# A change to a kernel

A Trainium2 kernel in raw Bass. Each change is traced through the code before it is run; then its result is given, and at the end why.

## The inputs

From the reference program:

~~~python
kernel_name = 'mk_gps_d2_gnn_r16_1dc33a'
~~~

The reference program's inputs, by name, type and shape:

~~~text
x: float32 [3125, 256]
src: int32 [50000]
dst: int32 [50000]
edge_attr_4: float32 [50000, 4]
edge_attr_8: float32 [50000, 8]
node_vec1: float32 [3125, 1]
L0_gnn_W1: float32 [256, 256]
L0_gnn_b1: float32 [256]
L0_gnn_W2: float32 [256, 256]
L0_gnn_b2: float32 [256]
L0_gnn_W_ih: float32 [768, 256]
L0_gnn_b_ih: float32 [768]
L0_gnn_W_hh: float32 [768, 256]
L0_gnn_b_hh: float32 [768]
L0_mix_wq: float32 [256, 256]
L0_mix_bq: float32 [256]
L0_mix_wk: float32 [256, 256]
L0_mix_bk: float32 [256]
L0_mix_wv: float32 [256, 256]
L0_mix_bv: float32 [256]
L0_mix_wo: float32 [256, 256]
L0_mix_bo: float32 [256]
L0_ffn_router_w1: float32 [256, 128]
L0_ffn_router_b1: float32 [128]
L0_ffn_router_w2: float32 [128, 6]
L0_ffn_router_b2: float32 [6]
L0_ffn_expert_w1: float32 [6, 256, 256]
L0_ffn_expert_b1: float32 [6, 256]
L0_ffn_expert_w2: float32 [6, 256, 256]
L0_ffn_expert_b2: float32 [6, 256]
L0_ffn_expert_w3: float32 [6, 256, 256]
L0_ffn_expert_b3: float32 [6, 256]
L1_gnn_W_sc0: float32 [64, 64]
L1_gnn_W_sc1: float32 [64, 64]
L1_gnn_W_lin1_0: float32 [64, 64]
L1_gnn_W_lin1_1: float32 [64, 64]
L1_gnn_fc_w0: float32 [8, 64]
L1_gnn_fc_w1: float32 [64, 256]
L1_gnn_W_lin2_0: float32 [128, 64]
L1_gnn_W_lin2_1: float32 [128, 64]
L1_mix_w_qkv: float32 [256, 1536]
L1_mix_w_out: float32 [512, 256]
L1_mix_b_out: float32 [256]
L1_ffn_router_w: float32 [8, 256]
L1_ffn_w1: float32 [8, 682, 256]
L1_ffn_w2: float32 [8, 256, 682]
L1_ffn_w3: float32 [8, 682, 256]
~~~

## The kernel

This version passes the check below. Parts that the changes do not touch are left out, as marked.

~~~python
from contextlib import ExitStack
import numpy as np
import concourse.bass as bass
from concourse import mybir
F32 = mybir.dt.float32
F32R = mybir.dt.float32r
BF16 = mybir.dt.bfloat16
I16 = mybir.dt.int16
F16 = mybir.dt.float16
I32 = mybir.dt.int32
U32 = mybir.dt.uint32
ALU = mybir.AluOpType
ACT = mybir.ActivationFunctionType
AX = mybir.AxisListType.X
N, D = 3125, 256
RT, NT = 128, 25
GT, NG = 5, 5
GC = RT * GT
MC, NM = 400, 8
NP = RT * NT
LASTROWS = N - RT * (NT - 1)
KD = D // 128
E, EC = 50000, 128
NCH = 392
UC = 4
NU = NCH // UC
# ... lines 27 to 33 stand in the diff
NW_COLS = NP + W
SPB = 125
KT = -(-N // SPB)
# ... lines 37 to 43 stand in the diff
PAD = 8
NCP = NCH + PAD
# ... lines 46 to 49 left out
HB = 5
GW, NGG = 448, 7
PARTS = 2
# ... lines 53 to 57 left out
SOON = (NGG - 1) * GW // RT
# ... lines 59 to 61 left out
E0, E1, HID1 = 6, 8, 682
# ... lines 63 to 69 left out
MUL = 64
NEG = -1e30
START = 16
# ... lines 73 to 76 left out
def build(nc, A, out, debug=None):
    top = ExitStack()
    names = [0]
    held = []
    def sems(*wanted):
        got = [nc.alloc_semaphore(name=n) for n in wanted]
        engines = (nc.gpsimd, nc.sync, nc.scalar, nc.vector, nc.tensor)
        for n, (sem, name) in enumerate(zip(got, wanted)):
            if "gathered" not in name:
                engines[n % len(engines)].sem_inc(sem, START)
        nc.all_engine_barrier()
        held.extend(got)
        return got
    def phase(f, *args):
        f(nc, *args)
        if held:
            nc.clear_and_free_semaphores(held)
            held.clear()
            nc.all_engine_barrier()
    def sb(ctx, name, shape, dt=F32):
        names[0] += 1
        return ctx.enter_context(nc.sbuf_tensor(f"{name}_{names[0]}", shape, dt))
    with top:
        x_rows = sb(top, "x_rows", [RT, NT, D])
        ident = sb(top, "ident", [128, 128])
# ... lines 102 to 106 left out
        eps_t = sb(top, "eps_t", [128, 1])
        crowded_t = sb(top, "crowded_t", [1, 1], I32)
        bank = [top.enter_context(nc.psum_tensor(f"bank{k}", [128, 512], F32)) for k in range(8)]
        h_dram = nc.dram_tensor("h_dram", (NP, D), F32).ap()
        base_dram = nc.dram_tensor("base_dram", (NU,), F32).ap()
        span_dram = nc.dram_tensor("span_dram", (NU,), F32).ap()
        a_dram = nc.dram_tensor("a_dram", (128, KT, NDT * DW), BF16).ap()
        deg_dram = nc.dram_tensor("deg_dram", (NP,), F32).ap()
        chunk_dram = [nc.dram_tensor(f"chunk_{e}_dram", (NCH,), F32).ap() for e in ("lo", "hi")]
# ... lines 116 to 118 left out
        ea8_dram = nc.dram_tensor("ea8_dram", (2 * 8, NCH * EC), F32).ap()
        hid_dram = nc.dram_tensor("hid_dram", (NIT, PARTS, 128, UE), F32).ap()
# ... lines 121 to 123 left out
        a_stored = [nc.alloc_semaphore(name=f"a_stored_{b}") for b in range(2)]
        att_in = nc.alloc_semaphore(name="a0_att_in")
        ctx_stat = top.enter_context(ExitStack())
        mean_var = sb(ctx_stat, "mean_var", [RT, NT, 2])
        ctx_carry = ExitStack()
        wkv = sb(ctx_carry, "wkv1", [128, KD, 2 * INNER])
        stat = sb(ctx_carry, "stat", [RT, NT, 6])
        std = sb(ctx_carry, "std", [RT, NT])
        rstd = sb(ctx_carry, "rstd", [RT, NT])
        carried = wkv[:, :, :].rearrange("p k n -> p (k n)")
        att_w = [carried[:, a:b].rearrange("p (k n) -> p k n", k=KD) for a, b in ((0, 1024), (1024, 1536), (1536, 2048))]
        with ExitStack() as ctx:
# ... lines 136 to 138 left out
            iota_at = sb(ctx, "iota_at", [EC, HALVES * KT * DH], F16)
# ... lines 140 to 148 stand in the diff
                for b in range(2):
                    sp.wait_ge(a_stored[b], (len(SETS) + 1 - b) // 2 * 16)
# ... lines 151 to 161 left out
            phase(gated_graph_by_edges, A, sems, sb, bank, tables, nf, h_dram, crowded_t)
            ctx_w.close()
            gates = sb(ctx, "gates", [RT, NT, 8])
# ... lines 165 to 173 stand in the diff
            xt = sb(ctx, "xt", [128, KD, NP])
# ... lines 175 to 179 left out
            rel = sb(ctx, "rel", [EC, NCH])
            base = sb(ctx, "base", [1, NU], I32)
            ea4 = sb(ctx, "ea4", [EC, NCH, 4])
            hid = sb(ctx, "hid", [128, HIDS, UE], F32R)
# ... lines 184 to 207 left out
def store_rows(nc, sems, x_rows, out):
    stored, = sems("out_stored")
    with nc.Block() as block:
        @block.sync
        def _(sp):
            sp.dma_start(out[0:RT * (NT - 1), :].rearrange("(t p) d -> p t d", p=RT),
                         x_rows[:, 0:NT - 1, :]).then_inc(stored, 16)
# ... lines 215 to 228 stand in the diff
        dst_f = sb(ctx, "dst_f", [EC, NCH])
# ... lines 230 to 255 left out
        first = sb(ctx, "first", [NRANGE, 1])
# ... lines 257 to 285 stand in the diff
                sp.wait_ge(ends_done, START + 2)
                for k in range(2):
                    sp.dma_start(chunk_dram[k].rearrange("(u c) -> u c", u=NU), ends[:, k, :]).then_inc(chunks_out, 16)
# ... lines 289 to 305 left out
            def _(pool):
# ... lines 307 to 315 left out
                nc.gpsimd.iota(iota_at_i[:, :].rearrange("p (h k c) -> p h k c", h=HALVES, k=KT),
                               pattern=[[DH * KT, HALVES], [1, KT], [KT, DH]], base=0, channel_multiplier=0).then_inc(iota_done, 1)
                nc.gpsimd.memset(ident[:, :], 0.0).then_inc(ident_zero, 1)
# ... lines 319 to 327 stand in the diff
                def then(ins):
                    ins.then_inc(step, 1)
# ... lines 330 to 392 left out
def norm_and_attention(nc, A, sems, sb, bank, x_rows, ident, mean_var, rstd, att_w, att_in, nf, gate_w, columns_stored,
# ... lines 394 to 403 left out
    HALF = 3 * D // 2
# ... lines 405 to 413 left out
    with ExitStack() as ctx:
        raw = [sb(ctx, f"raw{m}", [128, KD, 3 * D]) for m in range(2)]
# ... lines 416 to 426 left out
        zeros = sb(ctx, "zeros", [1, 512])
# ... lines 428 to 447 left out
        with nc.Block() as block:
# ... lines 449 to 720 left out
            def _(act):
# ... lines 722 to 762 left out
                for s in range(NT + 1):
                    g, j = divmod(s, QG)
                    if j < KD and g + 1 < NQ:
# ... lines 766 to 781 stand in the diff
    with ExitStack() as ctx:
        edge_rel = sb(ctx, "edge_rel", [EC, RELS, NCP])
# ... lines 784 to 795 stand in the diff
            eng.reg_mov(turns, 0)
            fetch(eng, at, 0)
            return at, turns, first, past
# ... lines 799 to 812 left out
        with nc.Block() as block:
            @block.sync
# ... lines 815 to 856 stand in the diff
                def marks(t, slot, u):
# ... lines 858 to 880 left out
            def _(pe):
# ... lines 882 to 889 left out
                for t in range(NDT):
# ... lines 891 to 895 left out
                    fetch(pe, at, t + 1)
                    with pe.Fori(first + 2, past, 2) as u:
                        v, slot = more_slot(pe, turns)
# ... lines 899 to 909 stand in the diff
                more = act.alloc_register("a_more_act")
                def relative(t):
                    nc.scalar.activation(edge_rel[:, t % RELS, :], edge_at[:, :], ACT.Identity, bias=tile_at[:, t:t + 1], scale=1.0)\
# ... lines 913 to 915 left out
                for n, (start, tiles) in enumerate(sets):
                    for t in range(start, start + tiles):
# ... lines 918 to 924 left out
                        for h in range(HALVES):
                            at = (t - start) * DW + h * DH
                            nc.scalar.activation(a_cols[n % 2][:, :, at:at + DH],
                                                 bank[(t % 2) * HALVES + h][:, 0:HW].rearrange("p (k c) -> p k c", k=KT),
# ... lines 929 to 942 stand in the diff
def gated_graph(nc, sems, sb, bank, nf, gate_w, a_dram, deg_dram, crowded_t):
# ... lines 944 to 964 left out
        a_cols = [sb(ctx, f"a_cols{b}", [128, HB, GW], BF16) for b in range(3)]
# ... lines 966 to 986 left out
            def _(pool):
                crowded = pool.value_load(crowded_t[0:1, 0:1], min_val=0, max_val=1)
                with pool.If(crowded < 1):
                    for n in range(GR):
                        cols = slice(n % NGG * GW, (n % NGG + 1) * GW)
                        pool.wait_ge(nf_high, START + n + 1)
                        nc.gpsimd.tensor_tensor(nf_g[1][:, :, :], nf[:, :, cols], nf_g[0][:, :, :], ALU.subtract).then_inc(nf_low, 1)
# ... lines 994 to 1163 left out
def gated_graph_by_edges(nc, A, sems, sb, bank, tables, nf, h_dram, crowded_t):
    RT, GT, NG, GC = 100, 4, 8, 400
# ... lines 1166 to 1173 left out
    with ExitStack() as ctx:
# ... lines 1175 to 1184 left out
        rel = sb(ctx, "rel", [EC, NCH])
        base = sb(ctx, "base", [1, NU], I32)
        idx = sb(ctx, "idx", [EC, 2, UC], I32)
        rows = [sb(ctx, f"rows{j}", [EC, D]) for j in range(ITC)]
# ... lines 1189 to 1207 left out
        with nc.Block() as block:
# ... lines 1209 to 1378 left out
            def _(act):
                crowded = act.value_load(crowded_t[0:1, 0:1], min_val=0, max_val=1)
                with act.If(crowded > 0):
                    act.wait_ge(w_in, START + 16 * 8)
                    act.wait_ge(bias_done, START + 1)
                    with act.Fori(0, STEPS) as s:
# ... lines 1385 to 1391 left out
                        with act.Fori(0, NG) as g:
                            for f in range(KD):
# ... lines 1394 to 1400 left out
                                nc.scalar.activation(n_t[:, f, :], t_t[:, f, :], ACT.Tanh,
                                                     bias=bih[:, 2 * KD + f:2 * KD + f + 1], scale=1.0).then_inc(n_done, 1)
# ... lines 1403 to 1413 stand in the diff
    with ExitStack() as ctx:
# ... lines 1415 to 1418 left out
        stat = sb(ctx, "stat", [RT, NT, 6])
        mean_var = sb(ctx, "mean_var", [RT, NT, 2])
        std = sb(ctx, "std", [RT, NT])
        rstd = sb(ctx, "rstd", [RT, NT])
        shift = sb(ctx, "shift", [RT, NT])
# ... lines 1424 to 1429 left out
        at = sb(ctx, "at", [RT, NT, 8], U32)
        at_f = sb(ctx, "at_f", [RT, NT, 8])
        wt = sb(ctx, "wt", [RT, NT, 2])
# ... lines 1433 to 1438 stand in the diff
            def _(sp):
                sp.dma_start(w1[:, :, :], A["L0_ffn_router_w1"].rearrange("(k p) n -> p k n", p=128)).then_inc(w_in, 16)
                sp.dma_start(w2[:, :], A["rw2_0"]).then_inc(w_in, 16)
                sp.dma_start(b1[:, :], A["L0_ffn_router_b1"].rearrange("(p o) -> p o", o=1)).then_inc(w_in, 16)
                sp.wait_ge(b2_zero, START + 1)
                sp.dma_start(b2[:, 0:count], A["L0_ffn_router_b2"].rearrange("(o n) -> o n", o=1).broadcast_to((RT, count)))\
# ... lines 1445 to 1454 stand in the diff
                    for t in range(a, b):
                        pe.wait_ge(added, START + t - 2)
# ... lines 1457 to 1532 left out
            def _(dve):
# ... lines 1534 to 1588 left out
                nc.vector.tensor_tensor(gates[:, :, :], gates[:, :, :], wt[:, :, 0:1].broadcast_to((RT, NT, 8)), ALU.mult)
# ... lines 1590 to 1602 stand in the diff
    WKV_AT = 2 * E0
    CENTRE_AT = 4 * E0
    with ExitStack() as ctx:
        mean = sb(ctx, "mean", [128, KD * 2 * HEADS1])
        w = [sb(ctx, f"ew{m}", [128, NM, KD, D], F32R) for m in range(PARTS)]
        b1 = sb(ctx, "eb1", [128, E0, KD])
        b2 = sb(ctx, "eb2", [128, E0, KD])
# ... lines 1610 to 1616 stand in the diff
        h1_r = sb(ctx, "h1_r", [128, KD, GW])
        h2_r = sb(ctx, "h2_r", [128, KD, GW])
# ... lines 1619 to 1625 stand in the diff
            g, step = divmod(i - 7, E0)
# ... lines 1627 to 1629 left out
            tiles = list(range(first, ready_tiles(g)))
            return tiles[step:step + 1] if g < NGG - 1 else (tiles if step == 0 else [])
        with nc.Block() as block:
            @block.sync
            def _(sp):
# ... lines 1635 to 1638 left out
                def gate_load(i):
                    g, e = divmod(i, E0)
                    cols = slice(g * GW, (g + 1) * GW)
                    if e == 0:
                        sp.wait_ge(l3_mm, START + (g - 2) * E0 + 1)
# ... lines 1644 to 1649 stand in the diff
                    sp.dma_start(b3_raw[r * E0:(r + 1) * E0, :], A["L0_ffn_expert_b3"]).then_inc(const_in, 16)
# ... lines 1651 to 1656 left out
                    weights(m)
# ... lines 1658 to 1675 stand in the diff
                    ins = nc.tensor.transpose(p_x[e // 4][0:NT, e % 4 * 128:e % 4 * 128 + RT], gates[:, :, e], ident[0:RT, 0:RT])
# ... lines 1677 to 1697 left out
                def layer3(i):
# ... lines 1699 to 1707 left out
                    for f in range(KD):
                        ins = product(p_y, f, 3 * e + 2, h2, i, False, e == E0 - 1)
# ... lines 1710 to 1719 stand in the diff
                    for t in turns(i):
                        pe.wait_ge(y_out, START + (i - 1) // E0 * KD)
# ... lines 1722 to 1731 stand in the diff
                    if m < NM:
                        act.wait_ge(raw_in[m % 4], m // 4 * 16 + 16)
# ... lines 1734 to 1747 left out
                def hidden2(i):
                    e = i % E0
                    for f in range(KD):
                        act.wait_ge(h2_mm, START + i * KD + f + 1)
# ... lines 1752 to 1757 stand in the diff
                    for f in range(KD):
                        nc.scalar.activation(xt[:, f, g * GW:(g + 1) * GW], p_y[f][:, 0:GW], ACT.Copy).then_inc(y_out, 1)
# ... lines 1760 to 1765 left out
                for i in range(NI + 1):
                    g, e = divmod(i, E0)
                    if g == 0:
                        for m in range(3 * i + 4, 3 * i + 7):
# ... lines 1770 to 1777 stand in the diff
                          .then_inc(std_done, 1)
                    if e == 2 and g + 1 < NGG:
# ... lines 1780 to 1785 stand in the diff
                    dve.wait_ge(x_high, START + g + 1)
                    nc.vector.tensor_tensor(x_p[1][:, g % 2, :, :], xt[:, :, g * GW:(g + 1) * GW], x_p[0][:, g % 2, :, :], ALU.subtract)\
# ... lines 1788 to 1833 left out
                for i in range(NI + 2):
# ... lines 1835 to 1839 left out
                    if e == 2 and g + 1 < NGG:
# ... lines 1841 to 1847 stand in the diff
                        centre(i - CENTRE_AT)
                    if i == NI:
# ... lines 1850 to 1853 left out
     std_done, r_done, rr_done, v_done, h_done, h_stored_0, h_stored_1, d_mm, dots_mm, c_done, fw_split) = sems(*("m_" + s for s in (
         "w_in edge_in const stat aggr late_std late_rstd normed turned copied k_mm v_mm h_mm k sq var std r rr v h h_stored_0 h_stored_1 "
         "d_mm dots_mm c fw_split").split()))
# ... lines 1857 to 1860 left out
    acc_e, rel, base, ea4, hid, fw1, wsc, wl2, z, bout = edge_w
# ... lines 1862 to 1865 left out
    PIECES = 20
# ... lines 1867 to 1871 left out
        zeros = sb(ctx, "zeros", [1, 512])
# ... lines 1873 to 1879 left out
        eps_t = sb(ctx, "eps", [RT, 1])
        p_k, p_v, p_h, p_x, acc = bank[0:2], bank[2:5], bank[5], bank[6], bank[7]
# ... lines 1882 to 1904 left out
            def _(pool):
                nc.gpsimd.memset(zeros[:, :], 0.0).then_inc(const_done, 1)
                nc.gpsimd.memset(xt[:, :, N:NP], 0.0).then_inc(const_done, 1)
                nc.gpsimd.memset(eps_t[:, :], EPS).then_inc(const_done, 1)
                nc.gpsimd.memset(dots[:, :, :], 0.0).then_inc(const_done, 1)
                for n in range(PIECES):
                    pool.wait_ge(d_mm, START + n + 3)
                    q, c = divmod(n, PIECES // 4)
                    nc.gpsimd.memset(acc_e[:, q, c * PIECE:(c + 1) * PIECE], 0.0)
# ... lines 1914 to 2078 left out
    acc, rel, base, ea4, hid, fw1, wsc, wl2, z, bout = edge_w
# ... lines 2080 to 2083 left out
        rows = [sb(ctx, f"rows{j}", [EC, D]) for j in range(ITC)]
# ... lines 2085 to 2089 left out
        stat = sb(ctx, "stat", [RT, NT, 6])
# ... lines 2091 to 2105 left out
            def _(sp):
                per_round = (NCH,)
                rounds, regs = begin(sp, "sp", per_round)
                with sp.Fori(0, rounds) as r:
                    chunks, = at_round(sp, regs, per_round)
                    for q in range(NU):
                        pair, u = divmod(q, 2)
                        sp.wait_ge(w_mm, chunks + max(q - HIDS + 1, 0) * UC)
                        for m in range(PARTS):
                            sp.dma_start(hid[m * MUL:(m + 1) * MUL, q % HIDS, :].bitcast(F32),
                                         hid_dram[pair, m, u * MUL:(u + 1) * MUL, :]).then_inc(hid_in[q % HIDS], 16)
                    next_round(sp, regs, per_round)
# ... lines 2118 to 2357 left out
     top_done, count_mm, marked, used) = sems(*("k_" + s for s in (
         "w_route std rstd normed turned copied lg_mm first_out rows_out weight weight_out iota step exp top count_mm marked used").split()))
    SETS = 4
    with ExitStack() as ctx:
        std = sb(ctx, "std", [RT, NT])
        rstd = sb(ctx, "rstd", [RT, NT])
        xn = sb(ctx, "xn", [RT, NT - GT, D])
        xt = sb(ctx, "xt", [128, 2, KD, RT])
# ... lines 2366 to 2370 left out
        at = sb(ctx, "at", [RT, NT, 8], U32)
# ... lines 2372 to 2385 left out
        both = sb(ctx, "both", [RT, NT, 8])
        sums = [sb(ctx, f"sums{c}", [RT, NT, 8]) for c in range(2)]
        before = sb(ctx, "before", [RT, RT])
# ... lines 2389 to 2414 left out
        p_x, p_lg, p_before, p_all, p_id = bank[0:2], bank[2], bank[3], bank[4], bank[5]
# ... lines 2416 to 2418 left out
            def _(sp):
                sp.dma_start(w1[:, :, :], A["rw1"].rearrange("(k p) n -> p k n", p=128)).then_inc(w_route, 16)
                load_experts(sp, A, w13, w2, w_in)
                sp.wait_ge(weight_done, START + 2)
                sp.dma_start(xn_dram[:, D:XW].rearrange("(t p) d -> p t d", p=RT), weight[:, :, :]).then_inc(weight_out, 16)
                sp.wait_ge(weight_out, START + 16)
            @block.gpsimd
            def _(pool):
                nc.gpsimd.iota(iota8_i[:, :], pattern=[[1, 8]], base=0, channel_multiplier=0)
                nc.gpsimd.iota(block_i[:, :], pattern=[[1, NBLK]], base=0, channel_multiplier=0)
                nc.gpsimd.iota(place_i[:, :], pattern=[[1, 128]], base=0, channel_multiplier=0)
                nc.gpsimd.iota(row_i[:, :], pattern=[[0, 1]], base=0, channel_multiplier=1)
                nc.gpsimd.iota(dump_i[:, :], pattern=[[128, NBLK]], base=NP * TOP, channel_multiplier=1)
                nc.gpsimd.memset(ones[:, :], 1.0).then_inc(iota_done, 1)
                pool.wait_ge(iota_done, START + 1)
                nc.gpsimd.affine_select(out=valid[:, :], in_=ones[:, 0:1], compare_op=ALU.is_ge, fill=0.0,
                                        base=LASTROWS - 1, pattern=[[0, 1]], channel_multiplier=-1)
                nc.gpsimd.affine_select(out=before[:, :], in_=ones[:, :], compare_op=ALU.is_gt, fill=0.0,
                                        base=0, pattern=[[1, RT]], channel_multiplier=-1).then_inc(iota_done, 1)
# ... lines 2438 to 2601 left out
def expert_swiglu(nc, sems, sb, bank, ident, expert_i, x_idx, y_idx, choice, xn_dram, y_rows, w13, w2, w_in, x_rows, out):
# ... lines 2603 to 2607 left out
    x_in, y_out = (x_in_0, x_in_1, x_in_2, x_in_3), (y_out_0, y_out_1, y_out_2, y_out_3)
    NH = len(HCH)
    UP = 3
    UW = -(-HID1 // UP) * 2
# ... lines 2612 to 2627 left out
        p_x, p_h, p_g, p_y = bank[0], bank[1:4], bank[4:6], bank[6]
        with nc.Block() as block:
            @block.sync
            def _(sp):
                sp.wait_ge(w_low, START + NBLK * UP)
                for b in range(RING):
                    sp.wait_ge(y_out[b], (NBLK - b + RING - 1) // RING * 16)
                for g, (a, b) in enumerate(groups):
                    r = RT if b < NT else LASTROWS
                    sp.dma_start(y[0:r, a:b, :, :], y_rows[a * RT * TOP:(b * RT - RT + r) * TOP, :].rearrange("(t p c) d -> p t c d", p=r, c=TOP))\
                      .then_inc(loaded[g], 16)
# ... lines 2639 to 2719 left out
                def split(n, i):
                    e = act.snap(at[n % 2], min_val=0, max_val=E1 - 1)
                    act.wait_ge(up_mm, START + (n - 1) * UP + i + 1)
                    act.wait_ge(w_low, START + (n - 1) * UP + i + 1)
                    nc.scalar.activation(w_up[0][:, :, cuts[i]], w13[:, bass.ds(e, 1), :, cuts[i]].rearrange("p o k n -> p (o k) n"),
                                         ACT.Copy).then_inc(w_high, 1)
# ... lines 2726 to 2771 left out
                def split(n, i):
                    e = dve.snap(at[n % 2], min_val=0, max_val=E1 - 1)
                    dve.wait_ge(w_high, START + n * UP + i + 1)
                    nc.vector.tensor_tensor(w_up[1][:, :, cuts[i]], w13[:, bass.ds(e, 1), :, cuts[i]].rearrange("p o k n -> p (o k) n"),
                                            w_up[0][:, :, cuts[i]], ALU.subtract).then_inc(w_low, 1)
# ... lines 2777 to 2823 left out
def layouts(i):
# ... lines 2825 to 2832 left out
    ea4, ea8 = np.zeros((NCH * EC, 4), np.float32), np.zeros((NCH * EC, 8), np.float32)
# ... lines 2834 to 2842 stand in the diff
    swap = np.r_[MUL:2 * MUL, 0:MUL]
    l0, l1 = np.asarray(i["L1_gnn_W_lin2_0"]), np.asarray(i["L1_gnn_W_lin2_1"])
# ... lines 2845 to 2848 left out
    a = {
# ... lines 2850 to 2863 left out
        "wsc": np.concatenate([np.concatenate([diag(i["L1_gnn_W_sc0"], i["L1_gnn_W_sc1"]), none], axis=1),
# ... lines 2865 to 2871 stand in the diff
        "w1_1": c(np.asarray(i["L1_ffn_w1"]).transpose(0, 2, 1)),
        "w3_1": c(np.asarray(i["L1_ffn_w3"]).transpose(0, 2, 1)),
# ... lines 2874 to 2885 left out
def kernel(**inputs):
# ... lines 2887 to 2890 left out
    args = {k[3:]: nc.dram_tensor(k, v.shape, mybir.dt.from_np(v.dtype), kind="ExternalInput").ap()
# ... lines 2892 to 2896 left out
~~~

## The check

Each version is built for the chip and then run in the instruction-level simulator with its race detector on. The run must end, and the outputs must be finite and agree with the reference within bounds. A version can fail by a data race, a semaphore race, a deadlock, NaN or inf, wrong values, a read of memory that it has not written, or a refusal by the build. The simulator fills memory that was never written with NaN and refuses most reads of bytes that still belong to an earlier tile. The race detector takes semaphore waits and drains, with what follows from them, as order. Queue order serves between TensorE's matmuls and transposes, except in the row-tile case below; on another engine it does not order a compute instruction's write after an earlier compute instruction's read, whatever the distance. It also counts as data races, when nothing orders them, two engines on one PSUM bank and 32-partition quadrant, reads included; two matmuls from different row tiles of one tiling mode into one bank and quadrant; and two Pool instructions in which different Q7 cores both read or both write the same 16 partitions, the cores being counted from each operand's start partition. A wait on an engine's compute instruction covers its earlier compute instructions. Most reads of SBUF or PSUM bytes last written under another tensor's name are refused, padding included.

## Change 1, to the kernel above

~~~diff
--- before.py
+++ after.py
@@ -27,7 +27,9 @@
 ITC = 2 * UC
 NIT = NU // 2
 HIDS = 7
-FIRST_HID, HID_AT_ONCE = 8, 3
+HE = 256
+PIECES = 2 * NIT
+FIRST_STEP = 5
 UE = UC * EC
 W = 80
 MAXROUNDS = -(-N // W)
@@ -37,7 +39,7 @@
 DH, HALVES = 20, 2
 DW = DH * HALVES
 NDT = -(-N // DW)
-SETS = [4] * 19 + [3]
+SETS = [5] * 15 + [4]
 AHEAD = 4
 PACK_BITS = 9
 NRANGE = -(-NDT // AHEAD) * AHEAD
@@ -140,9 +142,8 @@
             ranges = sb(ctx, "ranges", [1, NRANGE], I32)
             hots = (hot_lo, edge_at, tile_at, iota_at, ranges)
             phase(setup, A, sems, sb, x_rows, ident, iota_w, src_t, rel0, base_row, rounds_t, eps_t,
-                  base_dram, span_dram, chunk_dram, range_dram, hots, ea8_dram)
-            phase(adjacency, A, sems, sb, bank, hots, a_dram, a_stored, x_rows, eps_t, stat, mean_var, std, rstd, att_w, att_in,
-                  ea8_dram, hid_dram)
+                  base_dram, span_dram, chunk_dram, range_dram, hots)
+            phase(adjacency, A, sems, sb, bank, hots, a_dram, a_stored, x_rows, eps_t, stat, mean_var, std, rstd, att_w, att_in)
         with ExitStack() as ctx:
             nf = sb(ctx, "nf", [128, KD, NP])
             def columns_stored(sp):
@@ -165,9 +166,9 @@
             raw = [carried[:, b * KD * D:(b + 1) * KD * D].rearrange("p (k n) -> p k n", k=KD) for b in range(4)]
             wkv_in = nc.alloc_semaphore(name="m_wkv_in")
             raw_in = [nc.alloc_semaphore(name=f"e0_raw_in_{b}") for b in range(4)]
-            phase(gnn_to_experts, A, sems, sb, bank, ident, eps_t, nf, x_rows, gates, raw, raw_in)
+            phase(gnn_to_experts, A, sems, sb, bank, ident, eps_t, nf, x_rows, gates, raw, raw_in, ea8_dram)
             phase(expert_mlp, A, sems, sb, bank, nf, x_rows, ident, eps_t, gate_dram, gate_parts_dram, gates, raw, raw_in, wkv, wkv_in,
-                  stat, mean_var, std, rstd)
+                  stat, mean_var, std, rstd, ea8_dram, hid_dram)
         if debug == "l0":
             return store_rows(nc, sems, x_rows, out)
         with ExitStack() as ctx:
@@ -215,14 +216,11 @@
             sp.dma_start(out[RT * (NT - 1):N, :], x_rows[0:LASTROWS, NT - 1, :]).then_inc(stored, 16)
             sp.wait_ge(stored, START + 32)
 def setup(nc, A, sems, sb, x_rows, ident, iota_w, src_t, rel0, base_row, rounds_t, eps_t,
-          base_dram, span_dram, chunk_dram, range_dram, hots, ea8_dram):
+          base_dram, span_dram, chunk_dram, range_dram, hots):
     (x_in, src_in, dst_in, dst_c_in, ident_zero, ident_done, iota_done, step, ends_done, chunks_out, chunks_in, mm_done, mm_stored,
-     bc_loaded, tiles_done, range_out, range_in, ea_in, ea_high, ea_low, ea_stored) = sems(
+     bc_loaded, tiles_done, range_out, range_in) = sems(
          "x_in", "src_in", "dst_in", "dst_c_in", "ident_zero", "ident_done", "iota_done", "step", "ends_done", "chunks_out",
-         "chunks_in", "mm_done", "mm_stored", "bc_loaded", "tiles_done", "range_out", "range_in", "ea_in", "ea_high", "ea_low",
-         "ea_stored")
-    EP = 128 // 8
-    ea_cuts = [slice(h * NCH * EC // EP // 2, (h + 1) * NCH * EC // EP // 2) for h in range(2)]
+         "chunks_in", "mm_done", "mm_stored", "bc_loaded", "tiles_done", "range_out", "range_in")
     hot_lo, edge_at, tile_at, iota_at, ranges = hots
     with ExitStack() as ctx:
         dst_t = sb(ctx, "dst_t", [EC, NCH], I32)
@@ -257,29 +255,13 @@
         last = sb(ctx, "last", [NRANGE, 1])
         even = sb(ctx, "even", [NRANGE, 1], I32)
         range_i = sb(ctx, "range_i", [NRANGE, 1], I32)
-        ea = sb(ctx, "ea", [128, NCH * EC // EP])
-        ea_parts = [sb(ctx, f"ea_part{m}", [128, NCH * EC // EP], F32R) for m in range(PARTS)]
         with nc.Block() as block:
             @block.scalar
             def _(act):
-                def store(m, cut):
-                    act.dma_start(ea8_dram[m * 8:m * 8 + 8, :].rearrange("a (p n) -> (a p) n", p=EP)[:, cut],
-                                  ea_parts[m][:, cut].bitcast(F32)).then_inc(ea_stored, 16)
                 act.dma_start(src_t[:, :], A["src_t"]).then_inc(src_in, 16)
                 act.dma_start(dst_t[:, :], A["dst_t"]).then_inc(dst_in, 16)
-                act.dma_start(ea[:, :], A["ea8"].rearrange("a (p n) -> (a p) n", p=EP)).then_inc(ea_in, 16)
                 act.dma_start(x_rows[:, :, :], A["x_rows"]).then_inc(x_in, 16)
-                act.wait_ge(ea_in, START + 16)
-                for h, cut in enumerate(ea_cuts):
-                    nc.scalar.activation(ea_parts[0][:, cut], ea[:, cut], ACT.Copy).then_inc(ea_high, 1)
-                for h, cut in enumerate(ea_cuts):
-                    act.wait_ge(ea_high, START + h + 1)
-                    store(0, cut)
-                for h, cut in enumerate(ea_cuts):
-                    act.wait_ge(ea_low, START + h + 1)
-                    store(1, cut)
                 act.wait_ge(x_in, START + 16)
-                act.wait_ge(ea_stored, START + 64)
             @block.sync
             def _(sp):
                 sp.dma_start(dst_c[:, :, :], A["dst_c"].rearrange("u (c e) -> u c e", e=EC)).then_inc(dst_c_in, 16)
@@ -319,9 +301,6 @@
                 pool.wait_ge(ident_zero, START + 1)
                 nc.gpsimd.affine_select(out=ident[:, :], in_=ident[:, :], compare_op=ALU.not_equal, fill=1.0,
                                         base=0, pattern=[[-1, 128]], channel_multiplier=1).then_inc(ident_done, 1)
-                for h, cut in enumerate(ea_cuts):
-                    pool.wait_ge(ea_high, START + h + 1)
-                    nc.gpsimd.tensor_tensor(ea_parts[1][:, cut], ea[:, cut], ea_parts[0][:, cut], ALU.subtract).then_inc(ea_low, 1)
             @block.vector
             def _(dve):
                 n = [0]
@@ -766,16 +745,9 @@
                         elu(g + 1, j)
                     if s:
                         copy_back(s - 1)
-def adjacency(nc, A, sems, sb, bank, hots, a_dram, a_stored, x_rows, eps_t, stat, mean_var, std, rstd, att_w, att_in,
-              ea8_dram, hid_dram):
-    (rel_done, first_done, first_used, more_done, more_used, cols_done, stat_done, aggr_done, std_done, fw_in, fw_step, ea_zero,
-     ea_in_0, ea_in_1, hid_mm, silu_done, hid_high, hid_low, hid_out_0, hid_out_1) = sems(*("a_" + s for s in (
-        "rel first_done first_used more_done more_used cols stat aggr std fw_in fw_step ea_zero "
-        "ea_in_0 ea_in_1 hid_mm silu hid_high hid_low hid_out_0 hid_out_1").split()))
-    ea_in, hid_out = (ea_in_0, ea_in_1), (hid_out_0, hid_out_1)
-    def pairs_of(t):
-        a = t * HID_AT_ONCE if t < FIRST_HID else FIRST_HID * (HID_AT_ONCE - 1) + t
-        return range(min(a, NIT), min(a + (HID_AT_ONCE if t < FIRST_HID else 1), NIT))
+def adjacency(nc, A, sems, sb, bank, hots, a_dram, a_stored, x_rows, eps_t, stat, mean_var, std, rstd, att_w, att_in):
+    rel_done, first_done, first_used, more_done, more_used, cols_done, stat_done, aggr_done, std_done = sems(*("a_" + s for s in (
+        "rel first_done first_used more_done more_used cols stat aggr std").split()))
     hot_lo, edge_at, tile_at, iota_at, ranges = hots
     HW = KT * DH
     sets = [(sum(SETS[:n]), tiles) for n, tiles in enumerate(SETS)]
@@ -784,12 +756,6 @@
         hot_first = sb(ctx, "hot_first", [EC, 2, 2, HALVES * HW], BF16)
         hot_more = sb(ctx, "hot_more", [EC, SLOTS, 2, HALVES * HW], BF16)
         a_cols = [sb(ctx, f"a_cols{b}", [128, KT, max(SETS) * DW], BF16) for b in range(2)]
-        fw_raw = sb(ctx, "fw_raw", [128, 128])
-        fw_high = sb(ctx, "fw_high", [128, 128], F32R)
-        fw = sb(ctx, "fw", [128, 128], F32R)
-        ea = [sb(ctx, f"ea{b}", [128, UE], F32R) for b in range(2)]
-        hid_raw = sb(ctx, "hid_raw", [128, 2, UE])
-        hid = sb(ctx, "hid", [128, 2, PARTS, UE], F32R)
         def begin(eng, tag):
             at = [[eng.alloc_register(f"a_range{b}_{k}_{tag}") for k in range(AHEAD)] for b in range(2)]
             turns, first, past = (eng.alloc_register(f"a_{n}_{tag}") for n in ("turns", "first", "past"))
@@ -815,42 +781,9 @@
             def _(sp):
                 for w, name in zip(att_w, ("wkv0", "wq0", "wo0")):
                     sp.dma_start(w, A[name].rearrange("(k p) n -> p k n", p=128)).then_inc(att_in, 16)
-                def edges(i):
-                    for u in range(2):
-                        cols = slice((2 * i + u) * UE, (2 * i + u + 1) * UE)
-                        for at, rows in ((0, slice(0, 16)), (16, slice(0, 8))):
-                            r = rows.stop - rows.start
-                            sp.dma_start(ea[i % 2][32 * u + at:32 * u + at + r, :].bitcast(F32), ea8_dram[rows, cols]).then_inc(ea_in[i % 2], 16)
-                sp.dma_start(fw_raw[:, :], A["fw0"]).then_inc(fw_in, 16)
-                sp.wait_ge(ea_zero, START + 2)
-                edges(0)
-                edges(1)
-                for n, (start, tiles) in enumerate(sets):
-                    for t in range(start, start + tiles):
-                        for i in pairs_of(t):
-                            if i + 2 < NIT:
-                                sp.wait_ge(hid_mm, START + i + 1)
-                                edges(i + 2)
-                            sp.wait_ge(hid_low, START + i + 1)
-                            sp.dma_start(hid_dram[i].rearrange("m p e -> p m e"), hid[:, i % 2, :, :].bitcast(F32)).then_inc(hid_out[i % 2], 16)
-                    sp.wait_ge(cols_done, START + (start + tiles) * HALVES)
-                    sp.dma_start(a_dram[:, :, start * DW:(start + tiles) * DW], a_cols[n % 2][:, :, 0:tiles * DW]).then_inc(a_stored[n % 2], 16)
-                for b in range(2):
-                    sp.wait_ge(hid_out[b], START + (NIT - b + 1) // 2 * 16)
-            @block.gpsimd
-            def _(pool):
-                for b in range(2):
-                    nc.gpsimd.memset(ea[b][:, :].bitcast(F32), 0.0).then_inc(ea_zero, 1)
-                pool.wait_ge(fw_in, START + 16)
-                nc.gpsimd.tensor_copy(fw_high[:, :], fw_raw[:, :]).then_inc(fw_step, 1)
-                pool.wait_ge(fw_step, START + 1)
-                nc.gpsimd.tensor_tensor(fw[:, :], fw_raw[:, :], fw_high[:, :], ALU.subtract).then_inc(fw_step, 1)
-                pool.wait_ge(fw_step, START + 2)
-                for u in range(2):
-                    nc.gpsimd.tensor_copy(fw[32 * u:32 * u + 16, :], fw_raw[32 * u:32 * u + 16, :]).then_inc(fw_step, 1)
-                for i in range(NIT):
-                    pool.wait_ge(hid_high, START + i + 1)
-                    nc.gpsimd.tensor_tensor(hid[:, i % 2, 1, :], hid_raw[:, i % 2, :], hid[:, i % 2, 0, :], ALU.subtract).then_inc(hid_low, 1)
+                for n, (t, tiles) in enumerate(sets):
+                    sp.wait_ge(cols_done, START + (t + tiles) * HALVES)
+                    sp.dma_start(a_dram[:, :, t * DW:(t + tiles) * DW], a_cols[n % 2][:, :, 0:tiles * DW]).then_inc(a_stored[n % 2], 16)
             @block.vector
             def _(dve):
                 at, turns, first_reg, past_reg = begin(dve, "dve")
@@ -899,11 +832,6 @@
                         pe.wait_ge(more_done, START + v + 1)
                         turn(to, slot, u, False).then_inc(more_used, 1)
                         pe.reg_add(turns, turns, 1)
-                    for i in pairs_of(t):
-                        pe.wait_ge(fw_step, START + 4)
-                        pe.wait_ge(ea_in[i % 2], START + i // 2 * 64 + 64)
-                        pe.wait_ge(silu_done, START + i - 3)
-                        nc.tensor.matmul(bank[4 + i % 4][:, :], fw[:, :], ea[i % 2][:, :], start=True, stop=True).then_inc(hid_mm, 1)
             @block.scalar
             def _(act):
                 ranges_at, turns, _, rounds = begin(act, "act")
@@ -929,14 +857,6 @@
                                                  ACT.Copy).then_inc(cols_done, 1)
                         if t + RELS < NDT:
                             relative(t + RELS)
-                        for i in pairs_of(t):
-                            act.wait_ge(hid_mm, START + i + 1)
-                            act.wait_ge(hid_low, START + i - 1)
-                            nc.scalar.activation(hid_raw[:, i % 2, :], bank[4 + i % 4][:, :], ACT.Silu, scale=8.0 ** -0.5)\
-                              .then_inc(silu_done, 1)
-                            act.wait_ge(silu_done, START + i + 1)
-                            act.wait_ge(hid_out[i % 2], START + i // 2 * 16)
-                            nc.scalar.activation(hid[:, i % 2, 0, :], hid_raw[:, i % 2, :], ACT.Copy).then_inc(hid_high, 1)
                         if t == NDT - 2:
                             act.wait_ge(aggr_done, START + NT)
                             nc.scalar.activation(std[:, :], mean_var[:, :, 1], ACT.Sqrt, bias=eps_t[0:RT, :], scale=1.0).then_inc(std_done, 1)
@@ -1403,11 +1323,13 @@
                                 act.wait_ge(z_mm, START + q + 1)
                                 nc.scalar.activation(z_t[:, f, :], p_z[:, 0:GC], ACT.Sigmoid, bias=bsum[:, KD + f:KD + f + 1],
                                                      scale=1.0).then_inc(z_done, 1)
-def gnn_to_experts(nc, A, sems, sb, bank, ident, eps_t, nf, x_rows, gates, raw, raw_in):
+def gnn_to_experts(nc, A, sems, sb, bank, ident, eps_t, nf, x_rows, gates, raw, raw_in, ea8_dram):
     (w_in, b2_zero, back, added, stat_done, aggr_done, std_done, rstd_done, shift_done, normed, turned, copied, hid_mm, hid_done,
-     lg_mm, step, ex_done, iota_done, top_done) = sems(*("j_" + s for s in (
-         "w_in b2_zero back added stat aggr std rstd shift normed turned copied hid_mm hid lg_mm step exp iota top").split()))
+     lg_mm, step, ex_done, iota_done, top_done, ea_in, ea_high, ea_low, ea_stored) = sems(*("j_" + s for s in (
+         "w_in b2_zero back added stat aggr std rstd shift normed turned copied hid_mm hid lg_mm step exp iota top "
+         "ea_in ea_high ea_low ea_stored").split()))
     count = E0
+    EP = 128 // 8
     groups = [(0, 2), (2, 5), (5, 10), (10, 15), (15, 20), (20, 25)]
     group_of = [i for i, (a, b) in enumerate(groups) for t in range(a, b)]
     pairs = [(t, min(t + 2, NT)) for t in range(0, NT, 2)]
@@ -1433,6 +1355,8 @@
         one = sb(ctx, "one", [RT, NT, 8])
         iota_i = sb(ctx, "iota8i", [RT, 8], I32)
         iota_f = sb(ctx, "iota8", [RT, 8])
+        ea = sb(ctx, "ea", [128, NCH * EC // EP])
+        ea_parts = [sb(ctx, f"ea_part{m}", [128, NCH * EC // EP], F32R) for m in range(PARTS)]
         p_back, p_turn, p_hid, p_lg = bank[0:3], bank[3:5], bank[5:7], bank[7]
         with nc.Block() as block:
             @block.sync
@@ -1445,10 +1369,20 @@
                   .then_inc(w_in, 16)
                 for m in range(4):
                     sp.dma_start(raw[m][:, :, :], A[EXPERT_W[m % 3]][m // 3].rearrange("(k p) n -> p k n", p=128)).then_inc(raw_in[m], 16)
+                sp.dma_start(ea[:, :], A["ea8"].rearrange("a (p n) -> (a p) n", p=EP)).then_inc(ea_in, 16)
+                for at_row, part, ready in ((0, 0, ea_high), (8, 1, ea_low)):
+                    sp.wait_ge(ready, START + 1)
+                    sp.dma_start(ea8_dram[at_row:at_row + 8, :].rearrange("a (p n) -> (a p) n", p=EP), ea_parts[part][:, :].bitcast(F32))\
+                      .then_inc(ea_stored, 16)
+                sp.wait_ge(ea_stored, START + 32)
             @block.gpsimd
             def _(pool):
                 nc.gpsimd.memset(b2[:, :], NEG).then_inc(b2_zero, 1)
                 nc.gpsimd.iota(iota_i[:, :], pattern=[[1, 8]], base=0, channel_multiplier=0).then_inc(iota_done, 1)
+                pool.wait_ge(ea_in, 16 + START)
+                nc.gpsimd.tensor_copy(ea_parts[0][:, :], ea[:, :]).then_inc(ea_high, 1)
+                pool.wait_ge(ea_high, START + 1)
+                nc.gpsimd.tensor_tensor(ea_parts[1][:, :], ea[:, :], ea_parts[0][:, :], ALU.subtract).then_inc(ea_low, 1)
             @block.tensor
             def _(pe):
                 def backs(a, b):
@@ -1590,13 +1524,16 @@
                 then(nc.vector.tensor_tensor(one[:, :, :], one[:, :, :], wt[:, :, 1:2].broadcast_to((RT, NT, 8)), ALU.mult))
                 nc.vector.tensor_tensor(gates[:, :, :], gates[:, :, :], one[:, :, :], ALU.add)
 def expert_mlp(nc, A, sems, sb, bank, xt, x_rows, ident, eps_t, gate_dram, gate_parts_dram, gates, raw, raw_in, wkv, wkv_in,
-               stat, mean_var, std, rstd):
+               stat, mean_var, std, rstd, ea8_dram, hid_dram):
     (const_in, w_high, w_low, b3_high, b3_low, gate_turned, gate_done, gate_high, gate_low, gate_out,
      gate_in_0, gate_in_1, gate_in_2, gate_in_3, share_in_0, share_in_1, x_high, x_low, h1_mm, h1_raw, h1_high, h1_low,
-     h2_mm, h2_raw, h2_scaled, h2_high, h2_low, l3_mm, y_mm, y_out, turned, added, stat_done, aggr_done, std_done, centred) = sems(*("e0_" + s for s in (
+     h2_mm, h2_raw, h2_scaled, h2_high, h2_low, l3_mm, y_mm, y_out, turned, added, stat_done, aggr_done, std_done, centred,
+     fw_in, fw_step, ea_in_0, ea_in_1, ea_in_2, hid_mm, silu_done, hid_low, hid_out_0, hid_out_1) = sems(*("e0_" + s for s in (
          "const_in w_high w_low b3_high b3_low gate_turned gate gate_high gate_low gate_out "
          "gate_in_0 gate_in_1 gate_in_2 gate_in_3 share_in_0 share_in_1 x_high x_low h1_mm h1_raw h1_high h1_low "
-         "h2_mm h2_raw h2_scaled h2_high h2_low l3_mm y_mm y_out turned added stat aggr std centred").split()))
+         "h2_mm h2_raw h2_scaled h2_high h2_low l3_mm y_mm y_out turned added stat aggr std centred "
+         "fw_in fw_step ea_in_0 ea_in_1 ea_in_2 hid_mm silu hid_low hid_out_0 hid_out_1").split()))
+    ea_in, hid_out = (ea_in_0, ea_in_1, ea_in_2), (hid_out_0, hid_out_1)
     gate_in, share_in = (gate_in_0, gate_in_1, gate_in_2, gate_in_3), (share_in_0, share_in_1)
     NI = NGG * E0
     NM = 3 * E0
@@ -1610,7 +1547,12 @@
         b3_raw = sb(ctx, "eb3_raw", [3 * E0, D])
         b3_top = sb(ctx, "eb3_top", [3 * E0, D], F32R)
         b3 = sb(ctx, "eb3", [3 * E0, D], F32R)
-        gate_t = sb(ctx, "gate_t", [NT, E0, RT])
+        ea = [sb(ctx, f"ea{b}", [48, HE], F32R) for b in range(3)]
+        fw_raw = sb(ctx, "fw_raw", [48, 128])
+        fw_high = sb(ctx, "fw_high", [48, 128], F32R)
+        fw = sb(ctx, "fw", [48, 128], F32R)
+        hid = sb(ctx, "hid", [128, 2, PARTS, HE], F32R)
+        gate_t = hid[0:NT, :, :, :].rearrange("p b m n -> p (b m n)").bitcast(F32)[:, 0:E0 * RT].rearrange("p (e n) -> p e n", n=RT)
         gate_bc = [sb(ctx, f"gate_bc{b}", [128, GW]) for b in range(4)]
         share = [sb(ctx, f"share{b}", [3 * E0, GW], F32R) for b in range(2)]
         x_p = [sb(ctx, f"x_p{m}", [128, 2, KD, GW], F32R) for m in range(PARTS)]
@@ -1619,7 +1561,10 @@
         h1 = [sb(ctx, f"h1_{m}", [128, 2, KD, GW], F32R) for m in range(PARTS)]
         h2 = [sb(ctx, f"h2_{m}", [128, 2, KD, GW], F32R) for m in range(PARTS)]
         gate_p = [h2[m][0:NT, 1, :, :].rearrange("p k n -> p (k n)")[:, 0:E0 * RT].rearrange("p (e n) -> p e n", n=RT) for m in range(PARTS)]
-        p_h1, p_h2, p_y, p_x = bank[0:2], bank[2:4], bank[4:6], bank[6:8]
+        p_h1, p_h2, p_y, p_x, p_hid = bank[0:2], bank[2:4], bank[4:6], bank[6:8], bank[7]
+        def piece(i, spot):
+            n = 3 * (i - FIRST_STEP) + spot
+            return range(n, n + 1) if 0 <= n < PIECES else range(0)
         def ready_tiles(g):
             return NT if g == NGG - 1 else (g + 1) * GW // RT
         def turns(i):
@@ -1644,6 +1589,20 @@
                         sp.dma_start(share[g % 2][:, :].bitcast(F32), gate_parts_dram[:, cols]).then_inc(share_in[g % 2], 16)
                     sp.wait_ge(h2_scaled, START + i - 3)
                     sp.dma_start(gate_bc[i % 4][:, :], gate_dram[e:e + 1, cols].broadcast_to((128, GW))).then_inc(gate_in[i % 4], 16)
+                def edges(n):
+                    if n < PIECES:
+                        i, h = divmod(n, 2)
+                        units = ea8_dram.rearrange("(m a) (i u c) -> m i u a c", m=PARTS, i=NIT, u=2)[:, i, :, :, h * HE:(h + 1) * HE]
+                        sp.dma_start(ea[n % 3][0:16, :].bitcast(F32), units[0]).then_inc(ea_in[n % 3], 16)
+                        sp.dma_start(ea[n % 3][16:32, :].bitcast(F32), units[1]).then_inc(ea_in[n % 3], 16)
+                        sp.dma_start(ea[n % 3][32:48, :].bitcast(F32), units[0]).then_inc(ea_in[n % 3], 16)
+                def move(n):
+                    i, h = divmod(n, 2)
+                    sp.wait_ge(hid_mm, START + n + 1)
+                    edges(n + 3)
+                    sp.wait_ge(hid_low, START + n + 1)
+                    sp.dma_start(hid_dram[i, :, :, h * HE:(h + 1) * HE].rearrange("m p e -> p m e"), hid[:, n % 2, :, :].bitcast(F32))\
+                      .then_inc(hid_out[n % 2], 16)
                 for t, name in ((b1, "L0_ffn_expert_b1_t"), (b2, "L0_ffn_expert_b2_t")):
                     sp.dma_start(t[:, :, :], A[name]).then_inc(const_in, 16)
                 for r in range(3):
@@ -1658,18 +1617,39 @@
                 sp.wait_ge(gate_out, START + 64)
                 for i in range(4):
                     gate_load(i)
+                sp.dma_start(fw_raw[:, :], A["fw0"]).then_inc(fw_in, 16)
+                for n in range(3):
+                    edges(n)
                 for m in range(8, NM):
                     weights(m)
-                for i in range(4, NI):
-                    gate_load(i)
+                for i in range(4, NI + 4):
+                    for n in piece(i - 4, 0):
+                        move(n)
+                    if i < NI:
+                        gate_load(i)
+                    for spot in (1, 2):
+                        for n in piece(i - 4, spot):
+                            move(n)
                     if i == WKV_AT:
                         sp.wait_ge(w_low, START + NM)
                         sp.dma_start(wkv[:, :, :], A["wkv1"].rearrange("(k p) n -> p k n", p=128)).then_inc(wkv_in, 16)
+                for b in range(2):
+                    sp.wait_ge(hid_out[b], START + PIECES // 2 * 16)
             @block.gpsimd
             def _(pool):
                 for m in range(NM):
                     pool.wait_ge(w_high, START + m + 1)
                     nc.gpsimd.tensor_tensor(w[1][:, m, :, :], raw[m % 4][:, :, :], w[0][:, m, :, :], ALU.subtract).then_inc(w_low, 1)
+                pool.wait_ge(fw_in, START + 16)
+                nc.gpsimd.tensor_copy(fw_high[:, :], fw_raw[:, :]).then_inc(fw_step, 1)
+                pool.wait_ge(fw_step, START + 1)
+                nc.gpsimd.tensor_tensor(fw[:, :], fw_raw[:, :], fw_high[:, :], ALU.subtract).then_inc(fw_step, 1)
+                pool.wait_ge(fw_step, START + 2)
+                nc.gpsimd.tensor_copy(fw[0:32, :], fw_raw[0:32, :]).then_inc(fw_step, 1)
+                for n in range(PIECES):
+                    pool.wait_ge(silu_done, START + n + 1)
+                    nc.gpsimd.tensor_tensor(hid[:, n % 2, 1, :], hid[:, n % 2, 1, :].bitcast(F32), hid[:, n % 2, 0, :], ALU.subtract)\
+                      .then_inc(hid_low, 1)
             @block.tensor
             def _(pe):
                 for e in range(E0):
@@ -1710,10 +1690,17 @@
                         if e == E0 - 1 and f == 0:
                             ins.then_inc(y_mm, 1)
                     ins.then_inc(l3_mm, 1)
+                def edge_layer(n):
+                    pe.wait_ge(fw_step, START + 3)
+                    pe.wait_ge(gate_done, START + 1)
+                    pe.wait_ge(ea_in[n % 3], START + n // 3 * 48 + 48)
+                    pe.wait_ge(silu_done, START + n - 1)
+                    nc.tensor.matmul(p_hid[:, n % 2 * HE:(n % 2 + 1) * HE], fw[:, :], ea[n % 3][:, :], start=True, stop=True).then_inc(hid_mm, 1)
                 def turn(t):
                     pe.wait_ge(added, START + t - 1)
+                    at = t % 2 * D
                     for k in range(KD):
-                        ins = nc.tensor.transpose(p_x[t % 2][0:RT, k * 128:(k + 1) * 128], xt[:, k, t * RT:(t + 1) * RT], ident[:, :])
+                        ins = nc.tensor.transpose(p_x[0][0:RT, at + k * 128:at + (k + 1) * 128], xt[:, k, t * RT:(t + 1) * RT], ident[:, :])
                     ins.then_inc(turned, 1)
                 layer1(0)
                 for i in range(NI + 2):
@@ -1722,10 +1709,16 @@
                         turn(t)
                     if i + 1 < NI:
                         layer1(i + 1)
+                    for n in piece(i, 0):
+                        edge_layer(n)
                     if i < NI:
                         layer2(i)
+                    for n in piece(i, 1):
+                        edge_layer(n)
                     if 0 < i <= NI:
                         layer3(i - 1)
+                    for n in piece(i, 2):
+                        edge_layer(n)
             @block.scalar
             def _(act):
                 def weights(m):
@@ -1752,6 +1745,15 @@
                         act.wait_ge(h2_low, START + i)
                         nc.scalar.activation(h2_r[:, f, :], p_h2[f][:, 0:GW], ACT.Relu, bias=b2[:, e, f:f + 1], scale=1.0)\
                           .then_inc(h2_raw, 1)
+                def edge_layer(n):
+                    act.wait_ge(gate_out, START + 64)
+                    act.wait_ge(hid_mm, START + n + 1)
+                    act.wait_ge(hid_out[n % 2], START + n // 2 * 16)
+                    for m in range(PARTS):
+                        to = hid[:, n % 2, m, :]
+                        ins = nc.scalar.activation(to if m == 0 else to.bitcast(F32), p_hid[:, n % 2 * HE:(n % 2 + 1) * HE], ACT.Silu,
+                                                   scale=8.0 ** -0.5)
+                    ins.then_inc(silu_done, 1)
                 def output(g):
                     act.wait_ge(y_mm, START + g + 1)
                     act.wait_ge(l3_mm, START + g * E0 + E0)
@@ -1770,8 +1772,12 @@
                             weights(m)
                     if i + 1 < NI:
                         hidden1(i + 1)
+                    for n in piece(i, 0):
+                        edge_layer(n)
                     if i < NI:
                         hidden2(i)
+                    for n in piece(i, 1):
+                        edge_layer(n)
                     if i == NI - 1:
                         act.wait_ge(aggr_done, START + SOON)
                         nc.scalar.activation(std[:, 0:SOON], mean_var[:, 0:SOON, 1], ACT.Sqrt, bias=eps_t[0:RT, :], scale=1.0)\
@@ -1780,6 +1786,8 @@
                         x_part(g + 1)
                     if e == 0 and g:
                         output(g - 1)
+                    for n in piece(i, 2):
+                        edge_layer(n)
             @block.vector
             def _(dve):
                 def x_part(g):
@@ -1841,7 +1849,7 @@
                         x_part(g + 1)
                     for t in turns(i):
                         dve.wait_ge(turned, START + t + 1)
-                        nc.vector.tensor_tensor(x_rows[:, t, :], x_rows[:, t, :], p_x[t % 2][0:RT, 0:D], ALU.add).then_inc(added, 1)
+                        nc.vector.tensor_tensor(x_rows[:, t, :], x_rows[:, t, :], p_x[0][0:RT, t % 2 * D:(t % 2 + 1) * D], ALU.add).then_inc(added, 1)
                         if t < SOON:
                             statistics(t)
                     if 0 <= i - CENTRE_AT < 4:
@@ -2834,9 +2842,9 @@
     ea4[:E], ea8[:E] = i["edge_attr_4"], i["edge_attr_8"]
     pad8 = np.zeros((128, 8), np.float32)
     pad8[:, :E0] = i["L0_ffn_router_w2"]
-    fw0 = np.zeros((128, 128), np.float32)
+    fw0 = np.zeros((3, 2, 8, 2, MUL), np.float32)
     for u in range(2):
-        fw0[32 * u:32 * u + 24, MUL * u:MUL * u + MUL] = np.tile(np.asarray(i["L1_gnn_fc_w0"]), (3, 1))
+        fw0[:, u, :, u, :] = np.asarray(i["L1_gnn_fc_w0"])
     vec = np.concatenate([np.arange(MUL)] + [MUL + 3 * np.arange(MUL) + k for k in range(3)])
     qkv = np.asarray(i["L1_mix_w_qkv"])[vec]
     none = np.zeros((128, 128), np.float32)
@@ -2865,7 +2873,7 @@
                                np.concatenate([none, diag(i["L1_gnn_W_sc1"], i["L1_gnn_W_sc1"])], axis=1)]),
         "wl2": np.concatenate([diag(l0[:MUL], l1[MUL:]), diag(l1[MUL:], l1[MUL:]),
                                diag(l1[:MUL], l1[:MUL]), diag(l1[:MUL], l0[MUL:])[:, swap]]),
-        "fw0": fw0,
+        "fw0": fw0.reshape(48, 2 * MUL),
         "fw1": np.tile(np.asarray(i["L1_gnn_fc_w1"]), (2, 1)),
         "wkv1": c(qkv[:, INNER:]), "wq1_t": c(qkv[:, :INNER].T),
         "rw1": c(np.asarray(i["L1_ffn_router_w"]).T),
~~~

### Trace

1. Hunks in order.
- Constants: `HE = 256`, `PIECES = 2 * NIT` = 98, `FIRST_STEP = 5`; `SETS` becomes `[5] * 15 + [4]`.
- Top level: `ea8_dram` and `hid_dram` move from `setup`/`adjacency` to `gnn_to_experts`/`expert_mlp`.
- `setup`: the split of edge attributes, with `ea`, `ea_parts` and four semaphores, goes.
- `adjacency`: the edge layer, banks 4 to 7, and `fw`, `ea`, `hid` go; sync keeps only the `a_cols` stores.
- `gnn_to_experts`: gains `ea`, `ea_parts`, Pool split, sync stores.
- `expert_mlp`: gains `ea` (3 buffers of [48, 256]), `fw*`, `hid`, ten semaphores; `gate_t` becomes a view of `hid`; `p_hid = bank[7]`; the transposes of `turn` move from `p_x[t % 2]` to halves of `p_x[0]`, bank 6.
- `layouts`: `fw0` becomes 48 x 128.

2. `SETS`: 15*5 + 4 = 79, and NDT = ceil(3125/40) = 79. Stores alternate `a_stored[n % 2]` over 16 sets, 8 each, and the printed wait `(len(SETS) + 1 - b) // 2 * 16` gives 8*16 for both. Each `a_cols` grows from 25*160*2 = 8000 to 25*200*2 = 10000 bytes, while `fw`, `ea` and `hid` leave that scope. No trouble there.

3. `gnn_to_experts` split. Sync loads `ea` and increments `ea_in` by 16; Pool waits `16 + START`, copies to part 0, waits `ea_high`, subtracts into part 1. Sync stores rows 0 to 7 after `ea_high`, rows 8 to 15 after `ea_low`, then waits `START + 32`. The DRAM bytes have therefore landed before the phase ends. Three buffers of 3136*4 = 12544 bytes are added; the other sizes are partly left out, so no total can be formed.

4. The layout of the new matmul. 392*128 = 50176 = 49*2*512, so `(i u c)` has c = 512 and the two halves are 256 wide. `units[0]` is the high part, 2 units x 8 attributes, put in rows 0 to 15; `units[1]` the low part in 16 to 31; the high part again in 32 to 47. `fw` is the residual everywhere, then rows 0 to 31 are overwritten with the high part of the weight, the same copy of `fw_raw` as `fw_high`, after `fw_step` 2. Sum: high*high + low*high + high*residual. `fw0` reshaped from (3, 2, 8, 2, 64) has the same row order. Values agree. Whether the builder takes [2, 8, 256] as source for a [16, 256] destination is not shown; the element order matches.

5. Does the edge pipeline stall? Piece n runs in step 5 + n//3; the last, n = 97, in step 37, spot 1. Before step 5 the weights end with m = 17 (steps up to 4 issue m up to 18), so Pool reaches `fw`. PE at n waits `ea_in[n % 3] >= START + n//3*48 + 48`, three loads a piece. Loads 0 to 2 are issued ahead; load n+3 by `move(n)` after `hid_mm >= n + 1`. Sync iteration i does `move` for step i-4, then `gate_load(i)`, which waits for `h2_scaled >= START + i - 3`, again step i-4. The moves of a step follow PE work of that same step, and the gate is needed four steps later. No cycle in the printed lines.

6. `hid` reuse. ACT waits `hid_out[n % 2] >= START + n//2*16`, so pieces n-2 and before are stored; that store followed `hid_low`. Pool reads after `silu_done`, whose increment is on the second of two activations and covers the first. `gate_t` shares these bytes, under the same name, and ACT waits `gate_out >= START + 64` first. The aliasing holds as far as printed.

7. Bank 7. PE `edge_layer(n)` waits `silu_done >= START + n - 1`: activations 0 to n-2 are done, n-1 need not be. Piece n writes columns `n % 2 * 256` of `bank[7]`, and ACT may still read piece n-1 from the other half, on the same 128 partitions. Does something else order them? At step 5, PE runs edge 0, `layer2(5)`, edge 1. ACT runs `hidden1(6)`, Silu 0, `hidden2(5)`. `layer2(5)` needs the h1 results of step 5, produced by `hidden1(5)` a step earlier, before Silu 0; its waits are partly left out, yet nothing printed makes it wait for Silu 0. Edge 1 itself waits only `silu_done >= START + 0`, which holds at once. The PSUM page of the Trainium skill says that two engines collide in one bank and quadrant even at disjoint columns, so the halves give no protection.

8. Bank 6, printed in full. `turn(t)` waits `added >= START + t - 1`, so tiles 0 to t-2 are added. It then writes `p_x[0][0:RT, t % 2 * D ...]`. VectorE, after `turned >= START + t + 1`, reads `p_x[0]` in its half. Before the change, tiles t and t-1 lay in banks 6 and 7; now both lie in bank 6.
Middle groups take one tile a step, which might separate them by other waits. Take the last: SOON = 6*448//128 = 21, NI = 42, and i = 43 gives g = 6, step 0, so `turns(43)` returns every remaining tile, up to 24. PE issues `turn(22)` right after `turn(21)`; the wait is `added >= START + 21`, met by tiles 0 to 20. `turn(22)` also meets its `y_out` wait, unchanged over these tiles. VectorE's add of tile 21, reading columns 256 to 511, starts once `turned` reaches START + 22. The transposes of tile 22, columns 0 to 255, are then unordered with it: no wait in either direction. Both cover all four quadrants of bank 6.

9. Fault ranking. Build legality shows nothing doubtful beyond the DMA shape of step 4, and the waits form no cycle. Two bank conflicts stand: bank 7 from step 5 of the expert loop (ScalarE read against TensorE write), and bank 6 (VectorE read against TensorE write), fully printed in the tail. `turn`'s wait was written for two separate banks and the change folded them into halves of one. The forecast is a data race, with the bank 7 pair likely met first.

Verdict before the run: it fails with a data race (chance of passing: 5 in 100).

### Result

The version failed with a data race.

~~~text
PsumBankConflict: PSUM bank conflict (core 0): Activation READ(bank7) and the earlier PE WRITE(bank7) both use PSUM bank 7, partitions 0-31, and nothing orders them: the earlier instruction is PE instruction #9246 and engine Activation is only synchronized with PE instructions through #9233.
Prior Instruction I-30815 :  PE Matmult wait:S[e0_silu]>=16 out=[dt.float32@bank7_set+256:[[512, 128], [1, 256]]] in=[dt.float32r@ea1_175_set:[[256, 48], [1, 256]], dt.float32r@fw_179_set:[[128, 48], [1, 128]]] start_tensor_calc=True stop_tensor_calc=True tile_size=(64, 128) tile_position=(0, 0)  update:S[e0_hid_mm]++1
Current Instruction I-33162 : ACT Activation wait:S[e0_hid_out_0]>=16 out=[dt.float32r@hid_180_set:[[1024, 128], [1, 256]]] in=[dt.float32@bank7_set:[[512, 128], [1, 256]], 0, 0.3535533905932738, 0] func=ActivationFunctionType.Silu 
~~~

## Trying a fix

Step 7 found this: PE's `e0_silu>=16` is `edge_layer(1)`'s wait, START + 1 - 1, writing `bank7_set+256`; ACT's read at `bank7_set` is Silu 0. PE must wait for Silu n-1. Step 8's bank 6 slip likewise needs the add of tile t-1.

~~~diff
--- before.py
+++ after.py
@@ -1695,8 +1695,8 @@
                     pe.wait_ge(gate_done, START + 1)
                     pe.wait_ge(ea_in[n % 3], START + n // 3 * 48 + 48)
-                    pe.wait_ge(silu_done, START + n - 1)
+                    pe.wait_ge(silu_done, START + n)
                     nc.tensor.matmul(p_hid[:, n % 2 * HE:(n % 2 + 1) * HE], fw[:, :], ea[n % 3][:, :], start=True, stop=True).then_inc(hid_mm, 1)
                 def turn(t):
-                    pe.wait_ge(added, START + t - 1)
+                    pe.wait_ge(added, START + t)
                     at = t % 2 * D
                     for k in range(KD):
~~~

Each write to bank 7 or 6 now follows the last read of the other half, and each reader already waits for its own write. The tighter waits could close a cycle, but Silu n-1 and the add of tile t-1 need only PE work issued earlier in the printed order. VectorE's left-out lines before the adds, and a second fault hidden by the first, are the remaining risks. Chance of passing: 83 in 100.

The patched version passed the check.

The run confirms both waits together: no bank conflict remains and the program ends; the patched version was not run on a chip. This cures the fault. It gives up the overlap of matmul n with Silu n-1 and of tile t's transposes with tile t-1's add, so the halves buy nothing. The bank 6 edit was not run alone. The forecast leaves out that ScalarE's lines, too, are partly left out.

## Why change 1 failed

The deciding rule, from the Trainium skill's PSUM page and the check, is one bank and one 32-partition quadrant, whatever the columns. The kernel before the change used `bank[4 + i % 4]`, so neighbouring matmuls lay in different banks.

A chip would be harmed whenever the two overlap in time: the PSUM page measured TensorE writes against ScalarE reads, disjoint columns included, giving `PSUM_COLLISION` and wrong read data. This kernel on a chip is not run.

The trace in hindsight. The forecast was right. Step 7 decided it, and its pair (edge 1 against Silu 0, at step 5) is the one in the message; its claim about `layer2(5)` leaned on waits left out.

Step 1 is false in "sync keeps only the `a_cols` stores": the three `att_w` loads on sync in `adjacency` stay too.

Step 5 is false in "does `move` for step i-4, then `gate_load(i)`": only spot 0 moves before `gate_load(i)`; spots 1 and 2 move after it. It is also false in "issue m up to 18": `if m < NM` skips m = 18, so the weights end with m = 17 as the step also says.

Step 7 is false in "waits only": edge 1 also waits for `fw_step`, `gate_done` and `ea_in[1]`. None of these waits orders it after Silu 0, so the conclusion stands.

Step 8 is false in "printed in full", and step 9 in "fully printed in the tail": the lines that define `first` in `turns` are left out, so starting at tile 21 was assumed. Its bank 6 pair was never reported by a run. The patched version closes it with `START + t`.

The result leaves step 4's DMA shape unrefused by the build; space fits too. The patched version keeps step 5's pipeline and ends.

To carry over. When a double buffer is folded from two PSUM banks into two column halves of one, recount each "one behind" wait. Where the writer and a reader on another engine share a quadrant, the write must be ordered after the immediately preceding read, by a wait of its own or by what follows from other waits.
